# A change to a kernel

A Trainium2 kernel in raw Bass. Each change is traced through the code before it is run; then its result is given, and at the end why.

## The inputs

From the reference program:

~~~python
kernel_name = 'mk_adj_resnorm_d4_adj_r2_76e7c8'
~~~

The reference program's inputs, by name, type and shape:

~~~text
x: float32 [2048, 128]
adj: float32 [2048, 2048]
L0_gnn_W1: float32 [64, 128]
L0_gnn_W2: float32 [64, 64]
L0_gnn_W3: float32 [64, 128]
L0_gnn_U1: float32 [2, 128, 128]
L0_gnn_U2: float32 [2, 128, 128]
L0_gnn_ln_g: float32 [128]
L0_gnn_ln_b: float32 [128]
L1_gnn_gat_W: float32 [3, 128, 128]
L1_gnn_gat_a: float32 [3, 256, 1]
L1_gnn_edge_Wih: float32 [384, 128]
L1_gnn_edge_Whh: float32 [384, 128]
L1_gnn_edge_bih: float32 [384]
L1_gnn_edge_bhh: float32 [384]
L1_gnn_node_Wih: float32 [384, 128]
L1_gnn_node_Whh: float32 [384, 128]
L1_gnn_node_bih: float32 [384]
L1_gnn_node_bhh: float32 [384]
L2_gnn_W: float32 [128, 128]
L2_gnn_b: float32 [128]
L3_gnn_W: float32 [128, 128]
L3_gnn_B: float32 [128]
~~~

## The kernel

This version passes the check below. Parts that the changes do not touch are left out, as marked.

~~~python
import concourse.bass as bass
from concourse import mybir
from contextlib import ExitStack, contextmanager
F32 = mybir.dt.float32
BF16 = mybir.dt.bfloat16
I32 = mybir.dt.int32
ALU = mybir.AluOpType
ACT = mybir.ActivationFunctionType
AX = mybir.AxisListType
P = 128
N = 2048
D = 128
T = N // P
HEADS = 3
DA = 64
STEPS = 2
HALF = T // 2
TOP_P = 0.9
# ... lines 19 to 24 stand in the diff
ACT_TILES = 6
DVE_TILES = T - ACT_TILES
SEARCH = 18
assert RANGE_BITS == LAST_STEP * 2 ** SEARCH and N * 2.0 ** -16 < 1 - TOP_P
class Steps:
    def __init__(self, eng, sem):
        self.eng, self.sem, self.base, self.n = eng, sem, 0, 0
    def mark(self, ins):
        ins.then_inc(self.sem, 1)
        self.n += 1
    def wait(self):
        self.eng.wait_ge(self.sem, self.base + self.n)
    def link(self, ins):
        self.mark(ins)
        self.wait()
    @contextmanager
    def loop(self, start, end, per):
        base, n = self.base, self.n
        with self.eng.Fori(start, end) as i:
            self.base, self.n = (i - start if start else i) * per + (base + n), 0
            yield i
            assert self.n == per, (self.n, per)
        self.base, self.n = base, n + (end - start) * per
def build(nc, x, adj, adj_t, adj_diag, w1t, w2t, w3t, u1t, u2t, ln_g, ln_b, gat_w, gat_wt, gat_a,
          gru_w, gru_b, l2_w, l2_b, l3_w, l3_b, out):
    ctx = ExitStack()
    with ctx:
        def sb(name, shape, dt=F32):
            return ctx.enter_context(nc.sbuf_tensor(name, shape, dt))
        def sem(name):
            return ctx.enter_context(nc.semaphore(name))
        arena = sb("arena", [P, 49184])
        def at(word, *shape):
            n = 1
            for s in shape:
                n *= s
            v = arena[:, word:word + n]
            if len(shape) == 2:
                v = v.rearrange("p (a b) -> p a b", b=shape[1])
            if len(shape) == 3:
                v = v.rearrange("p (a b c) -> p a b c", b=shape[1], c=shape[2])
            return v
        def at16(word, *shape):
            n = 1
            for s in shape:
                n *= s
            v = arena[:, word:word + n // 2].bitcast(BF16)
            if len(shape) == 2:
                v = v.rearrange("p (a b) -> p a b", b=shape[1])
            return v
# ... lines 75 to 90 left out
        ln_out = h
        h_t = at(2048, N)
        hw = at(7168, T, HEADS * D)
# ... lines 94 to 108 stand in the diff
        sup_t = at(41984, N)
        edge_out, node_out = at(7168, T, D), at(9216, T, D)
        rz = [at(11264, 2 * D), at(11520, 2 * D)]
        cand = [at(11776, D), at(11904, D)]
        tanhed = [at(12032, D), at(12160, D)]
        diff = at(12288, D)
# ... lines 115 to 124 stand in the diff
        g_row, b_row = sb("g_row", [P, D]), sb("b_row", [P, D])
        ga, gw = sb("ga", [P, 2 * HEADS]), sb("gw", [P, HEADS * D])
        gwt = at(46080, HEADS, D)
        w_l2, w_l3 = sb("w_l2", [P, D]), sb("w_l3", [P, D])
        b_l2, b_l3 = sb("b_l2", [P, D]), sb("b_l3", [1, D])
        def stat(name, n=T, dt=F32):
            return sb(name, [P, n], dt)
        diag = stat("diag")
        neg_max, mass_all, target = stat("neg_max"), stat("mass_all"), stat("target")
        low, trial, high = stat("low"), stat("trial", dt=I32), stat("high", dt=I32)
        low_i = stat("low_i", dt=I32)
        mass, over, under, mass_high = stat("mass"), stat("over"), stat("under", dt=I32), stat("mass_high")
        step_size = stat("step_size", 1)
        neg_trial, excess, signs = [stat(c, ACT_TILES) for c in ("neg_trial", "excess", "signs")]
        room = stat("room")
        row_sum, row_inv = stat("row_sum"), stat("row_inv")
# ... lines 141 to 151 stand in the diff
        w_in, x_in_sem, gat_in, gru_in, out_done = sem("w_in"), sem("x_in_sem"), sem("gat_in"), sem("gru_in"), sem("out_done")
        consts = sem("consts")
        v_steps, p_steps = sem("v_steps"), sem("p_steps")
        node_rows = sem("node_rows")
        turned_ps, turned_sb = sem("turned_ps"), sem("turned_sb")
        q1_ps, q1_sb, q_ps, q_sb, k_ps, k_sb = [sem(n) for n in ("q1_ps", "q1_sb", "q_ps", "q_sb", "k_ps", "k_sb")]
        q_staged, logits, row_max, exp_slots = sem("q_staged"), sem("logits"), sem("row_max"), sem("exp_slots")
        chunk_in = [sem("chunk_in0"), sem("chunk_in1")]
        r_slots, r_ps = sem("r_slots"), sem("r_ps")
        dropped, kept_ready, half_ps, half_sb = sem("dropped"), sem("kept_ready"), sem("half_ps"), sem("half_sb")
        a_ps, a_slots = sem("a_ps"), sem("a_slots")
        u_ps, z_done = sem("u_ps"), sem("z_done")
        searched, trials, act_mass = sem("searched"), sem("trials"), sem("act_mass")
        a_steps = sem("a_steps")
# ... lines 166 to 178 stand in the diff
        y_ready, yT_ps, yT_sb = sem("y_ready"), sem("yT_ps"), sem("yT_sb")
        c2_in = [sem("c2_in0"), sem("c2_in1")]
        a2_ps, a2_sb, o2_ps, o2_sb = sem("a2_ps"), sem("a2_sb"), sem("o2_ps"), sem("o2_sb")
# ... lines 182 to 188 stand in the diff
        def _(sp):
            for dst, src in ((xa[:, :, 0:D], x), (xf[:, :, 0:D], x), (z, x), (w1[:, :], w1t), (w2[:, :], w2t),
                             (w3[:, :], w3t), (u1[:, :, :], u1t), (u2[:, :, :], u2t), (g_row[:, :], ln_g),
                             (b_row[:, :], ln_b), (ga[:, :], gat_a), (w_l2[:, :], l2_w), (w_l3[:, :], l3_w),
                             (b_l2[:, :], l2_b), (b_l3[:, :], l3_b), (diag[:, :], adj_diag)):
                sp.dma_start(dst, src).then_inc(w_in, 16)
            sp.dma_start(gw[:, :], gat_w).then_inc(gat_in, 16)
            def stream(src, dst, loaded, used, uses, before=0):
                for b in range(2):
                    sp.dma_start(dst[b], src[b]).then_inc(loaded[b], 16)
                with sp.Fori(1, T // 2) as i:
                    for b in range(2):
                        for u, (per, base) in zip(used, uses):
                            sp.wait_ge(u, (i * 2 + (b - 1)) * per + base)
                        sp.dma_start(dst[b], src[bass.ds(i * 2 + b, 1)].rearrange("a p t c -> p (a t) c")
                                     ).then_inc(loaded[b], 16)
            for n in range(STEPS):
                if n:
                    sp.wait_ge(a_ps, T * n)
                stream(adj_t, chunk0, chunk_in, [r_ps], [(1, T * n)])
            sp.wait_ge(z_done, STEPS)
# ... lines 210 to 237 stand in the diff
        @block.tensor
        def _(pe):
            def turn(dst, src, done):
                for t in range(T):
                    mm = nc.tensor.transpose(dst[:, P * t:P * t + P], src[:, t, 0:D], ident[:, :])
                mm.then_inc(done, 1)
            pe.wait_ge(consts, 3)
            pe.wait_ge(w_in, 16 * W_LOADS)
            turn(wide[0], xa, turned_ps)
            for n in range(STEPS):
                pe.wait_ge(turned_sb, 1 + 2 * n)
                for c in range(4):
                    mm = nc.tensor.matmul(wide[1][:, 512 * c:512 * c + 512], w1[:, :], xa_t[:, 512 * c:512 * c + 512], start=True, stop=True)
                mm.then_inc(q1_ps, 1)
# ... lines 252 to 254 left out
                for c in range(4):
                    mm = nc.tensor.matmul(wide[0][:, 512 * c:512 * c + 512], w2[:, :], t1_t[:, 512 * c:512 * c + 512], start=True, stop=True)
                mm.then_inc(q_ps, 1)
                for c in range(4):
                    mm = nc.tensor.matmul(wide[1][:, 512 * c:512 * c + 512], w3[:, :], xa_t[:, 512 * c:512 * c + 512], start=True, stop=True)
# ... lines 260 to 262 left out
                with pe.Fori(0, T // 2) as i:
                    for b in range(2):
                        pe.wait_ge(q_staged, i * 2 + (T * n + b + 1))
                        pe.wait_ge(exp_slots, i * 2 + (T * n + b + 1))
                        for c in range(4):
                            mm = nc.tensor.matmul(wide[b][:, 512 * c:512 * c + 512], q_block[b][:, :],
# ... lines 269 to 271 left out
                with pe.Fori(0, T // 2) as i:
                    for b in range(2):
                        pe.wait_ge(chunk_in[b], i * 16 + (16 * (T // 2) * n + 16))
                        pe.wait_ge(r_slots, i * 2 + (T * n + b + 1))
                        for j in range(T):
                            mm = nc.tensor.matmul(bank(b, D + 1), chunk0[b][:, j, :], xf[:, j, :], start=(j == 0), stop=(j == T - 1))
                        mm.then_inc(r_ps, 1)
                pe.wait_ge(r_slots, T * (n + 1) + 2)
                with pe.Fori(0, T // 2) as i:
                    for b in range(2):
                        pe.wait_ge(kept_ready, i * 2 + (T * n + b + 2))
                        pe.wait_ge(a_slots, i * 2 + (T * n + b + 1))
                        for s in range(2):
                            for j in range(HALF):
                                k = HALF * s + j
                                mm = nc.tensor.transpose(wide[0][:, P * k:P * k + P], kept[b][:, P * k:P * k + P], ident[:, :])
                            mm.then_inc(half_ps, 1)
                        for s in range(2):
                            pe.wait_ge(half_sb, i * 4 + (2 * T * n + 2 * b + s + 1))
                            for j in range(HALF):
                                k = HALF * s + j
                                mm = nc.tensor.matmul(bank(4 + b, D + 1), kept_t[s][:, j, :], xa[:, k, :], start=(k == 0), stop=(k == T - 1))
                        mm.then_inc(a_ps, 1)
                pe.wait_ge(node_rows, n + 1)
                turn(wide[0], xf, turned_ps)
                turn(wide[1], xa, turned_ps)
                pe.wait_ge(turned_sb, 3 + 2 * n)
                for t in range(T):
                    nc.tensor.matmul(wide[0][:, P * t:P * t + P], xf_t[:, P * t:P * t + P], u1[:, n, :], start=True, stop=False)
                    mm = nc.tensor.matmul(wide[0][:, P * t:P * t + P], xa_t[:, P * t:P * t + P], u2[:, n, :], start=False, stop=True)
                mm.then_inc(u_ps, 1)
# ... lines 303 to 320 stand in the diff
            pe.wait_ge(gat_in, 32)
            for k in range(HEADS):
                mm = nc.tensor.matmul(wide[1][:, 2 * k:2 * k + 2], gwt[:, k, :], ga[:, 2 * k:2 * k + 2], start=True, stop=True)
            mm.then_inc(u12_ps, 1)
            pe.wait_ge(u12_rep, 1)
            pe.wait_ge(hT_sb, 1)
            for r in range(2 * HEADS):
# ... lines 328 to 330 left out
                for c in range(4):
                    cs = slice(512 * c, 512 * c + 512)
                    nc.tensor.matmul(wide[r % 2][:, cs], u_rep[:, 2 * k, :], pm_t[s][:, cs], start=True, stop=False)
                    mm = nc.tensor.matmul(wide[r % 2][:, cs], u_rep[:, 2 * k + 1, :], pm_t[1 - s][:, cs], start=False, stop=True)
                mm.then_inc(e_ps, 1)
            pe.wait_ge(e_copied, 2 * HEADS)
            for t in range(T):
                if t >= 8:
# ... lines 339 to 364 stand in the diff
                    pe.wait_ge(gru_slots, n + 1)
                    ps = bank(n % 4, 4 * D)
                    ts = slice(P * t, P * t + P)
                    nc.tensor.matmul(ps, ones[0:2, :], gru_bs[0:2, c, :], start=True, stop=False)
                    nc.tensor.matmul(ps[:, 0:3 * D], gates_t[:, ts], gru_ws[:, 2 * c, :], start=False, stop=False)
                    nc.tensor.matmul(ps[:, 0:2 * D], h_t[:, ts], gru_ws[:, 2 * c + 1, 0:2 * D], start=False, stop=False)
                    nc.tensor.matmul(ps[:, 3 * D:4 * D], h_t[:, ts], gru_ws[:, 2 * c + 1, 2 * D:3 * D], start=False, stop=True).then_inc(gru_ps, 1)
            pe.wait_ge(y_ready, 1)
            turn(wide[1], y, yT_ps)
            with pe.Fori(0, T // 2) as i:
                for b in range(2):
                    pe.wait_ge(c2_in[b], i * 16 + 16)
                    pe.wait_ge(a2_sb, i * 2 + (b + 1))
                    for j in range(T):
                        mm = nc.tensor.matmul(bank(b, P), y[:, j, :], chunk[b][:, j, :], start=(j == 0), stop=(j == T - 1))
                    mm.then_inc(a2_ps, 1)
            pe.wait_ge(a2_sb, T + 2)
            for t in range(T):
                mm = nc.tensor.matmul(wide[0][:, P * t:P * t + P], z_t[:, P * t:P * t + P], w_l2[:, :], start=True, stop=True)
            mm.then_inc(o2_ps, 1)
            pe.wait_ge(layer_in, 3)
            turn(wide[0], h, xT_ps)
            pe.wait_ge(xT_sb, 1)
            for t in range(T):
                nc.tensor.matmul(wide[1][:, P * t:P * t + P], x3_t[:, P * t:P * t + P], w_l3[:, :], start=True, stop=False)
                mm = nc.tensor.matmul(wide[1][:, P * t:P * t + P], ones[0:1, :], b_l3[0:1, :], start=False, stop=True)
            mm.then_inc(msg_ps, 1)
# ... lines 392 to 405 stand in the diff
            act.sem_inc(exp_slots, 2)
            act.sem_inc(r_slots, 2)
            act.sem_inc(a_slots, 2)
            act.wait_ge(turned_ps, 1)
            copy(xa_t, wide[0][:, :]).then_inc(turned_sb, 1)
            for n in range(STEPS):
                act.wait_ge(q1_ps, n + 1)
                copy(t1_t, wide[1][:, :]).then_inc(q1_sb, 1)
                act.wait_ge(q_ps, n + 1)
                copy(q_t, wide[0][:, :]).then_inc(q_sb, 1)
                act.wait_ge(k_ps, n + 1)
                copy(k_t, wide[1][:, :]).then_inc(k_sb, 1)
# ... lines 418 to 445 left out
                with act.Fori(0, T // 2) as i:
                    for b in range(2):
                        for s in range(2):
                            act.wait_ge(half_ps, i * 4 + (2 * T * n + 2 * b + s + 1))
                            copy(kept_t[s], wide[0][:, 1024 * s:1024 * s + 1024]).then_inc(half_sb, 1)
                        act.wait_ge(a_ps, i * 2 + (T * n + b + 1))
                        copy(probs[:, bass.ds(i * 2 + b, 1), 0:D + 1], bank(4 + b, D + 1)).then_inc(a_slots, 1)
                act.wait_ge(turned_ps, 2 + 2 * n)
                copy(xf_t, wide[0][:, :]).then_inc(turned_sb, 1)
                act.wait_ge(turned_ps, 3 + 2 * n)
                copy(xa_t, wide[1][:, :]).then_inc(turned_sb, 1)
            def root(k):
                act.wait_ge(var_ready, k + 1)
                nc.scalar.activation(s_sd[:, :], s_var[:, :], ACT.Sqrt).then_inc(sd_ready, 1)
# ... lines 460 to 472 stand in the diff
                act.wait_ge(e_ps, r + 1)
                copy(e_rows[:, r, :], wide[r % 2][:, :]).then_inc(e_copied, 1)
            for t in range(T):
                act.wait_ge(hw_ps, t + 1)
                copy(hw[:, t, :], bank(t % 8, HEADS * D)).then_inc(hw_sb, 1)
# ... lines 478 to 490 stand in the diff
                act.wait_ge(gru_ps, n + 1)
                if n >= 2:
                    act.wait_ge(gru_slots, n + 3)
                nc.scalar.activation(rz[b], ps[:, 0:2 * D], ACT.Sigmoid).then_inc(gru_rz, 1)
# ... lines 495 to 500 left out
            copy(y_t, wide[1][:, :]).then_inc(yT_sb, 1)
            root(3)
            act.wait_ge(xT_ps, 1)
            copy(x3_t, wide[0][:, :]).then_inc(xT_sb, 1)
# ... lines 505 to 528 stand in the diff
            pool.sem_inc(kept_ready, 1)
            pool.memset(ident[:, :], 0.0).then_inc(p_steps, 1)
# ... lines 531 to 533 left out
            pool.memset(not_ident[:, :], 1.0).then_inc(p_steps, 1)
            pool.wait_ge(p_steps, 2)
            pool.affine_select(out=not_ident[:, :], in_=not_ident[:, :], compare_op=ALU.not_equal, fill=0.0, base=0,
# ... lines 537 to 542 stand in the diff
                with pool.Fori(0, T // 2) as i:
                    for b in range(2):
                        pool.wait_ge(dropped, i * 2 + (T * n + b + 1))
                        pool.wait_ge(a_slots, i * 2 + (T * n + b + 1))
# ... lines 547 to 577 stand in the diff
        @block.vector
        def _(dve):
            st = Steps(dve, v_steps)
            v = nc.vector
            link = st.link
            def over_cols(s):
                return s[:, :].rearrange("p (t o) -> p t o", o=1).to_broadcast([P, T, D])
            def rows(a):
                return a.rearrange("p a n -> p (a n)")
            dve.wait_ge(w_in, 16 * W_LOADS)
            for n in range(STEPS):
# ... lines 589 to 647 left out
                sums = probs[:, :, D:D + 1].rearrange("p t o -> p (t o)")
# ... lines 649 to 673 left out
            dve.wait_ge(z_done, STEPS)
            layer_norm(0, z, z)
            link(v.tensor_tensor(z, z, g_row[:, :].rearrange("p (o d) -> p o d", o=1).to_broadcast([P, T, D]), ALU.mult))
            link(v.tensor_tensor(z, z, b_row[:, :].rearrange("p (o d) -> p o d", o=1).to_broadcast([P, T, D]), ALU.add))
            dve.wait_ge(x_in_sem, 16)
            link(v.tensor_tensor(z, z, x_in, ALU.add))
            layer_norm(1, z, h, layer_in)
            dve.wait_ge(layer_in, 1)
            link(v.tensor_copy(h3[0], h))
            link(v.tensor_tensor(split_rest, h, h3[0], ALU.subtract))
# ... lines 684 to 747 stand in the diff
                with st.loop(0, T // 4, 12) as i:
                    for q in range(4):
                        n = i * 4 + (T * c + q + 1)
                        b, ps = q % 2, bank(q, 4 * D)
                        t = bass.ds(i * 4 + q, 1)
                        dve.wait_ge(gru_rz, n)
                        link(v.tensor_tensor(cand[b], rz[b][:, 0:D], ps[:, 3 * D:4 * D], ALU.mult))
                        v.tensor_tensor(cand[b], cand[b], ps[:, 2 * D:3 * D], ALU.add).then_inc(gru_cand, 1)
# ... lines 756 to 758 left out
                        v.tensor_tensor(rows(dst[:, t, :]), diff, tanhed[b], ALU.add).then_inc(gru_slots, 1)
# ... lines 760 to 765 left out
            v.tensor_scalar(s_var[:, :], row_sum[:, :], 1.0, None, ALU.add).then_inc(deg_ready, 1)
# ... lines 767 to 770 left out
            v.tensor_tensor(y, h, over_cols(d_inv), ALU.mult).then_inc(y_ready, 1)
            dve.wait_ge(yT_sb, 1)
            with dve.Fori(0, T // 2) as i:
                for b in range(2):
                    cs = bass.ds(i * (2 * P) + P * b, P)
                    dve.wait_ge(a2_ps, i * 2 + (b + 1))
                    v.tensor_tensor(z_t[:, cs], bank(b, P), y_t[:, cs], ALU.add).then_inc(a2_sb, 1)
            dve.wait_ge(o2_ps, 1)
            link(v.tensor_tensor(l2_out, wide[0][:, :].rearrange("p (t d) -> p t d", d=D), over_cols(d_inv), ALU.mult))
# ... lines 780 to 806 stand in the diff
def lay_out(i):
    import numpy as np
    a = {k: np.asarray(v) for k, v in i.items()}
    adj = a["adj"]
    gru = [a[f"L1_gnn_{k}_{w}"].T for k in ("edge", "node") for w in ("Wih", "Whh")]
    zero = np.zeros(D, np.float32)
    bias = []
# ... lines 814 to 848 left out
~~~

## The check

Each version is built for the chip and then run in the instruction-level simulator with its race detector on. The run must end, and the outputs must be finite and agree with the reference within bounds. A version can fail by a data race, a semaphore race, a deadlock, NaN or inf, wrong values, a read of memory that it has not written, or a refusal by the build. The simulator fills memory that was never written with NaN and refuses most reads of bytes that still belong to an earlier tile.

## Change 1, to the kernel above

~~~diff
--- before.py
+++ after.py
@@ -19,6 +19,7 @@
 BIG = 9.0e15
 EPS = 1e-5
 ALPHA = 0.2
+TINY = 1e-18
 ONE_BITS = 127 * 2 ** 23
 RANGE_BITS = 2 ** 27
 LAST_STEP = 512
@@ -94,15 +95,19 @@
         h3 = [at16(4096 + 1024 * k, T, D) for k in range(3)]
         split_rest = at(7168, T, D)
         e_rows = at(13312, 2 * HEADS, N)
-        mask = [[at16(13312 + 1024 * (2 * b + s), T, P) for s in range(2)] for b in range(2)]
+        mask = [at16(13312 + 2048 * b, T, 2 * P) for b in range(2)]
+        guess = [at(17408, N), at(19456, N)]
+        quot = [at(21504, N), at(23552, N)]
         ns_t = at(25600, N)
         pm_t = [at(27648, N), at(29696, N)]
         u_rep = at(44032, 2 * HEADS, P)
-        chunk = [at(31744, T, P), at(33792, T, P)]
-        row = [at(35840, N), at(0, N)]
+        chunk4 = [at(31744 + 2048 * b, T, P) for b in range(4)]
+        size = [at(39936, N), at(41984, N)]
+        chunk = chunk4[0:2]
+        row = at(35840, N)
         support = at(4096, T, D)
         turned = [at(27648, T, P), at(29696, T, P)]
-        scores = [[at(37888 + 2048 * (2 * b + s), N) for s in range(2)] for b in range(2)]
+        scores = [[at(w + 2048 * m, N) for m in range(2)] for w in (37888, 41984, 0)]
         no_edge = [at16(46080, N), at16(6144, N)]
         gru_ws = at(37888, 4, 3 * D)
         gru_bs = at(39424, 2, 4 * D)
@@ -115,10 +120,7 @@
         y, y_t, z_t = at(7168, T, D), at(9216, N), at(11264, N)
         l2_out = at(13312, T, D)
         x3_t, msg = at(7168, N), at(9216, T, D)
-        recip = [at(13312, N), at(15360, N)]
-        sens = [at(17408, N), at(19456, N)]
-        weight = [at(25600, T, P), at(27648, T, P)]
-        l3_out = at(4096 + 7168, T, D)
+        l3_out, diag_msg = at(11264, T, D), at(13312, T, D)
         ident, not_ident, ones = sb("ident", [P, P]), sb("not_ident", [P, P]), sb("ones", [2, P])
         w1, w2, w3 = sb("w1", [P, P]), sb("w2", [P, P]), sb("w3", [P, P])
         u1, u2 = sb("u1", [P, STEPS, D]), sb("u2", [P, STEPS, D])
@@ -141,11 +143,13 @@
         q_block = [sb(f"q_block{b}", [P, P]) for b in range(2)]
         s_sum, s_mean, s_var, s_sd, s_inv, s_new = [stat("ln_" + c) for c in ("sum", "mean", "var", "sd", "inv", "new")]
         u12 = stat("u12", 2 * HEADS)
-        top = [[stat(f"top{b}{s}", 1) for s in range(2)] for b in range(2)]
-        neg_top = [stat(f"neg_top{b}", 1) for b in range(2)]
-        denom = [[stat(f"denom{b}{s}", 1) for s in range(2)] for b in range(2)]
+        top = [[stat(f"top{b}{m}", 1) for m in range(2)] for b in range(3)]
+        neg_top = [stat(f"neg_top{b}", 1) for b in range(3)]
+        denom = [[stat(f"denom{b}{m}", 1) for m in range(2)] for b in range(3)]
         denom_all, denom_inv = stat("denom_all", 2 * HEADS), stat("denom_inv", 1)
-        d_inv, minus_one = stat("d_inv"), stat("minus_one", 1)
+        near_diag, diag_safe = stat("near_diag"), stat("diag_safe")
+        d_inv, minus_one, tiny = stat("d_inv"), stat("minus_one", 1), stat("tiny", 1)
+        near_dram = nc.dram_tensor("near_weights", (T, P, T, P), F32, kind="Internal").ap()
         wide = [ctx.enter_context(nc.psum_tensor(f"wide{b}", [P, N], F32)) for b in range(2)]
         def bank(b, n):
             return wide[b // 4][:, 512 * (b % 4):512 * (b % 4) + n]
@@ -166,13 +170,17 @@
         var_ready, sd_ready = sem("var_ready"), sem("sd_ready")
         layer_in = sem("layer_in")
         h_split = sem("h_split")
+        c4_in = [sem(f"c4_in{b}") for b in range(4)]
+        guess_ready, resid_ready, quot_slots, sens_ready, cut_done = [sem(c) for c in ("guess_ready", "resid_ready", "quot_slots", "sens_ready", "cut_done")]
+        near_out = [sem("near_out0"), sem("near_out1")]
+        diag_inv, diag_sens = sem("diag_inv"), sem("diag_sens")
         no_diag, masks, p1_ps, p1_slots = sem("no_diag"), sem("masks"), sem("p1_ps"), sem("p1_slots")
         hT_ps, hT_sb = sem("hT_ps"), sem("hT_sb")
         u12_ps, u12_rep, e_ps, e_copied, e_done = sem("u12_ps"), sem("u12_rep"), sem("e_ps"), sem("e_copied"), sem("e_done")
         hw_ps, hw_sb = sem("hw_ps"), sem("hw_sb")
-        row_in = [sem("row_in0"), sem("row_in1")]
+        row_in = sem("row_in")
         g_chunk_in = [sem("g_chunk_in0"), sem("g_chunk_in1")]
-        g_diag, edges, g_scores, g_exp, g_sum = sem("g_diag"), sem("edges"), sem("g_scores"), sem("g_exp"), sem("g_sum")
+        row_ready, chunk_ready, edges, g_scores, g_exp, g_sum = sem("row_ready"), sem("chunk_ready"), sem("edges"), sem("g_scores"), sem("g_exp"), sem("g_sum")
         g_turned, g_mult, g_ps, g_used = sem("g_turned"), sem("g_mult"), sem("g_ps"), sem("g_used")
         sup_done, gT_ps, gT_sb = sem("sup_done"), sem("gT_ps"), sem("gT_sb")
         gru_ps, gru_rz, gru_cand, gru_tanh, gru_slots = sem("gru_ps"), sem("gru_rz"), sem("gru_cand"), sem("gru_tanh"), sem("gru_slots")
@@ -182,7 +190,7 @@
         deg_ready, deg_sd = sem("deg_ready"), sem("deg_sd")
         xT_ps, xT_sb, msg_ps, msg_sb = sem("xT_ps"), sem("xT_sb"), sem("msg_ps"), sem("msg_sb")
         c3_in = [sem("c3_in0"), sem("c3_in1")]
-        inv3, square3, sens3, weight_slots, o3_ps, o3_slots = [sem(n) for n in ("inv3", "square3", "sens3", "weight_slots", "o3_ps", "o3_slots")]
+        o3_ps, o3_slots = sem("o3_ps"), sem("o3_slots")
         block = ctx.enter_context(nc.Block())
         W_LOADS = 16
         @block.sync
@@ -210,28 +218,42 @@
             sp.dma_start(x_in, x).then_inc(x_in_sem, 16)
             sp.wait_ge(layer_in, 1)
             sp.dma_start(gwt, gat_wt).then_inc(gat_in, 16)
-            stream(adj_t, chunk, chunk_in, [p1_ps], [(1, 0)])
+            for b in range(4):
+                sp.dma_start(chunk4[b], adj_t[b]).then_inc(c4_in[b], 16)
+            def near_and_next(i, b, more):
+                sp.wait_ge(cut_done, i * 4 + (b + 1))
+                sp.dma_start(near_dram[bass.ds(i * 4 + b, 1)].rearrange("a p t c -> p (a t c)"), quot[b % 2]).then_inc(near_out[b % 2], 16)
+                if more:
+                    sp.wait_ge(p1_ps, i * 4 + (b + 1))
+                    sp.dma_start(chunk4[b], adj_t[bass.ds(i * 4 + (b + 4), 1)].rearrange("a p t c -> p (a t) c")).then_inc(c4_in[b], 16)
+            with sp.Fori(0, T // 4 - 1) as i:
+                for b in range(4):
+                    near_and_next(i, b, True)
+            for b in range(4):
+                near_and_next(T // 4 - 1, b, False)
             sp.wait_ge(p1_ps, T)
             sp.wait_ge(hw_sb, T)
-            rows2d = adj
+            sp.dma_start(row, adj[0]).then_inc(row_in, 16)
             for b in range(2):
-                sp.dma_start(row[b], rows2d[b]).then_inc(row_in[b], 16)
                 sp.dma_start(chunk[b], adj_t[b]).then_inc(g_chunk_in[b], 16)
-            with sp.Fori(1, T // 2) as i:
+            with sp.Fori(0, T // 2 - 1) as i:
                 for b in range(2):
-                    sp.wait_ge(edges, i * 2 + (b - 1))
-                    sp.dma_start(row[b], rows2d[bass.ds(i * 2 + b, 1)].rearrange("a p c -> p (a c)")
-                                 ).then_inc(row_in[b], 16)
-                    sp.wait_ge(g_mult, (i * 2 + (b - 1)) * HEADS)
-                    sp.dma_start(chunk[b], adj_t[bass.ds(i * 2 + b, 1)].rearrange("a p t c -> p (a t) c")
+                    sp.wait_ge(edges, i * 2 + (b + 1))
+                    sp.dma_start(row, adj[bass.ds(i * 2 + (b + 1), 1)].rearrange("a p c -> p (a c)")).then_inc(row_in, 16)
+                    sp.wait_ge(g_mult, i * (2 * HEADS) + (b + 1) * HEADS)
+                    sp.dma_start(chunk[b], adj_t[bass.ds(i * 2 + (b + 2), 1)].rearrange("a p t c -> p (a t) c")
                                  ).then_inc(g_chunk_in[b], 16)
+            sp.wait_ge(edges, T - 1)
+            sp.dma_start(row, adj[T - 1]).then_inc(row_in, 16)
             sp.wait_ge(g_turned, T * HEADS)
             sp.dma_start(gru_ws, gru_w).then_inc(gru_in, 16)
             sp.dma_start(gru_bs[0:2], gru_b).then_inc(gru_in, 16)
             sp.wait_ge(g_mult, T * HEADS)
             stream(adj_t, chunk, c2_in, [a2_ps], [(1, 0)])
             sp.wait_ge(a2_ps, T)
-            stream(adj_t, chunk, c3_in, [weight_slots], [(1, 2)])
+            for b in range(2):
+                sp.wait_ge(near_out[b], 16 * (T // 2))
+            stream(near_dram, chunk, c3_in, [o3_ps], [(1, 0)])
             sp.wait_ge(layer_in, 4)
             sp.dma_start(out, h).then_inc(out_done, 16)
             sp.wait_ge(out_done, 16)
@@ -303,18 +325,18 @@
             pe.wait_ge(layer_in, 1)
             pe.wait_ge(z_done, STEPS)
             pe.wait_ge(h_split, 1)
-            with pe.Fori(0, T // 2) as i:
-                for b in range(2):
-                    pe.wait_ge(no_diag, i * 2 + (b + 1))
-                    pe.wait_ge(p1_slots, i * 2 + (b + 1))
+            with pe.Fori(0, T // 4) as i:
+                for b4 in range(4):
+                    b = b4 % 2
+                    pe.wait_ge(no_diag, i * 4 + (b4 + 1))
+                    pe.wait_ge(p1_slots, i * 4 + (b4 + 1))
                     for j in range(T):
-                        nc.tensor.matmul(bank(b, P), h[:, j, :], chunk[b][:, j, :], start=(j == 0), stop=(j == T - 1))
-                    pe.wait_ge(masks, i * 2 + (b + 1))
-                    for s in range(2):
-                        for part in range(3):
-                            for j in range(T):
-                                mm = nc.tensor.matmul(bank(b, 3 * P)[:, P * (s + 1):P * (s + 2)], h3[part][:, j, :], mask[b][s][:, j, :],
-                                                      start=(part == 0 and j == 0), stop=(part == 2 and j == T - 1))
+                        nc.tensor.matmul(bank(b, P), h[:, j, :], chunk4[b4][:, j, :], start=(j == 0), stop=(j == T - 1))
+                    pe.wait_ge(masks, i * 4 + (b4 + 1))
+                    for part in range(3):
+                        for j in range(T):
+                            mm = nc.tensor.matmul(bank(b, 3 * P)[:, P:3 * P], h3[part][:, j, :], mask[b][:, j, :],
+                                                  start=(part == 0 and j == 0), stop=(part == 2 and j == T - 1))
                     mm.then_inc(p1_ps, 1)
             pe.wait_ge(p1_slots, T + 2)
             turn(wide[0], h, hT_ps)
@@ -339,26 +361,39 @@
                     pe.wait_ge(hw_sb, t - 7)
                 nc.tensor.matmul(bank(t % 8, HEADS * D), h_t[:, P * t:P * t + P], gw[:, :], start=True, stop=True).then_inc(hw_ps, 1)
             pe.wait_ge(hw_sb, T)
-            def attention(i, b, k):
-                g = i * (2 * HEADS) + (HEADS * b + k)
-                s = (HEADS * b + k) % 2
-                pe.wait_ge(g_sum, g + 1)
+            def turn_head(i, g):
+                s = g % 3
+                pe.wait_ge(g_sum, i * (2 * HEADS) + (g + 1))
                 for j in range(T):
                     mm = nc.tensor.transpose(wide[0][:, P * j:P * j + P], scores[s][0][:, P * j:P * j + P], ident[:, :])
                 mm.then_inc(g_turned, 1)
-                pe.wait_ge(g_mult, g + 1)
-                pe.wait_ge(g_used, g + 1)
+            def multiply_head(i, g):
+                pe.wait_ge(g_mult, i * (2 * HEADS) + (g + 1))
+                pe.wait_ge(g_used, i * (2 * HEADS) + (g + 1))
+                k = g % HEADS
                 for j in range(T):
-                    mm = nc.tensor.matmul(bank(4 + s, D), turned[s][:, j, :], hw[:, j, D * k:D * k + D], start=(j == 0), stop=(j == T - 1))
+                    mm = nc.tensor.matmul(bank(4 + g % 2, D), turned[g % 2][:, j, :], hw[:, j, D * k:D * k + D], start=(j == 0), stop=(j == T - 1))
                 mm.then_inc(g_ps, 1)
-            with pe.Fori(0, T // 2) as i:
-                for b in range(2):
-                    for k in range(HEADS):
-                        attention(i, b, k)
+            def turn_after(i, g):
+                pe.wait_ge(g_mult, i * (2 * HEADS) + g)
+                turn_head(i, g)
+            turn_head(0, 0)
+            for g in range(1, 2 * HEADS):
+                turn_after(0, g)
+                multiply_head(0, g - 1)
+            with pe.Fori(1, T // 2) as i:
+                for g in range(2 * HEADS):
+                    turn_after(i, g)
+                    if g:
+                        multiply_head(i, g - 1)
+                    else:
+                        multiply_head(i - 1, 2 * HEADS - 1)
+            multiply_head(T // 2 - 1, 2 * HEADS - 1)
             pe.wait_ge(sup_done, 1)
             turn(wide[0], support, gT_ps)
+            turn(wide[1], h, gT_ps)
             pe.wait_ge(gru_in, 32)
-            pe.wait_ge(gT_sb, 1)
+            pe.wait_ge(gT_sb, 2)
             for c, gates_t in enumerate((ns_t, sup_t)):
                 for t in range(T):
                     n = T * c + t
@@ -392,14 +427,16 @@
             pe.wait_ge(msg_sb, 1)
             with pe.Fori(0, T // 2) as i:
                 for b in range(2):
-                    pe.wait_ge(weight_slots, i * 2 + (b + 3))
+                    pe.wait_ge(c3_in[b], i * 16 + 16)
                     pe.wait_ge(o3_slots, i * 2 + (b + 1))
                     for j in range(T):
-                        mm = nc.tensor.matmul(bank(b, D), weight[b][:, j, :], msg[:, j, :], start=(j == 0), stop=(j == T - 1))
+                        mm = nc.tensor.matmul(bank(b, D), chunk[b][:, j, :], msg[:, j, :], start=(j == 0), stop=(j == T - 1))
                     mm.then_inc(o3_ps, 1)
         @block.scalar
         def _(act):
             copy = nc.scalar.copy
+            def flat(a):
+                return a.rearrange("p t c -> p (t c)")
             ast = Steps(act, a_steps)
             act.sem_inc(a_steps, 1)
             ast.n = 1
@@ -460,13 +497,43 @@
             root(0)
             root(1)
             act.sem_inc(p1_slots, 2)
-            with act.Fori(0, T // 2) as i:
-                for b in range(2):
-                    act.wait_ge(p1_ps, i * 2 + (b + 1))
-                    cs = bass.ds(i * (2 * P) + P * b, P)
-                    copy(ns_t[:, cs], bank(b, P))
-                    copy(pm_t[0][:, cs], bank(b, 2 * P)[:, P:2 * P])
-                    copy(pm_t[1][:, cs], bank(b, 3 * P)[:, 2 * P:3 * P]).then_inc(p1_slots, 1)
+            act.wait_ge(diag_inv, 1)
+            ast.link(nc.scalar.activation(near_diag[:, :], near_diag[:, :], ACT.Square, bias=minus_one[:, :]))
+            nc.scalar.activation(near_diag[:, :], near_diag[:, :], ACT.Exp, scale=-2.0).then_inc(diag_sens, 1)
+            def inverse(i, b4):
+                b = b4 % 2
+                act.wait_ge(no_diag, i * 4 + (b4 + 1))
+                act.wait_ge(quot_slots, i * 4 + (b4 + 1))
+                ast.link(nc.scalar.activation(size[b], flat(chunk4[b4]), ACT.Abs))
+                ast.link(nc.scalar.activation(guess[b], size[b], ACT.Ln, bias=tiny[:, :]))
+                nc.scalar.activation(guess[b], guess[b], ACT.Exp, scale=-1.0).then_inc(guess_ready, 1)
+            def decay(i, b4):
+                b = b4 % 2
+                act.wait_ge(quot_slots, i * 4 + (b4 + 3))
+                ast.link(nc.scalar.activation(quot[b], quot[b], ACT.Square))
+                nc.scalar.activation(quot[b], quot[b], ACT.Exp, scale=-2.0).then_inc(sens_ready, 1)
+            def sums(i, b4):
+                b = b4 % 2
+                act.wait_ge(p1_ps, i * 4 + (b4 + 1))
+                cs = bass.ds(i * (4 * P) + P * b4, P)
+                copy(ns_t[:, cs], bank(b, P))
+                copy(pm_t[0][:, cs], bank(b, 2 * P)[:, P:2 * P])
+                copy(pm_t[1][:, cs], bank(b, 3 * P)[:, 2 * P:3 * P]).then_inc(p1_slots, 1)
+            inverse(0, 0)
+            for b4 in range(1, 4):
+                inverse(0, b4)
+                decay(0, b4 - 1)
+                sums(0, b4 - 1)
+            with ast.loop(1, T // 4, 12) as i:
+                for b4 in range(4):
+                    inverse(i, b4)
+                    for f in (decay, sums):
+                        if b4:
+                            f(i, b4 - 1)
+                        else:
+                            f(i - 1, 3)
+            decay(T // 4 - 1, 3)
+            sums(T // 4 - 1, 3)
             act.wait_ge(hT_ps, 1)
             copy(h_t, wide[0][:, :]).then_inc(hT_sb, 1)
             for r in range(2 * HEADS):
@@ -478,13 +545,15 @@
             with act.Fori(0, T // 2) as i:
                 for b in range(2):
                     for k in range(HEADS):
-                        s = (HEADS * b + k) % 2
+                        s = (HEADS * b + k) % 3
                         act.wait_ge(g_scores, i * (2 * HEADS) + (HEADS * b + k + 1))
                         for m in range(2):
                             nc.scalar.activation(scores[s][m], scores[s][m], ACT.Exp, bias=neg_top[s][:, :],
                                                  accum_out=denom[s][m][:, :]).then_inc(g_exp, 1)
             act.wait_ge(gT_ps, 1)
             copy(sup_t, wide[0][:, :]).then_inc(gT_sb, 1)
+            act.wait_ge(gT_ps, 2)
+            copy(h_t, wide[1][:, :]).then_inc(gT_sb, 1)
             act.sem_inc(gru_slots, 4)
             for n in range(2 * T):
                 b, ps = n % 2, bank(n % 4, 4 * D)
@@ -505,24 +574,10 @@
             act.wait_ge(msg_ps, 1)
             copy(msg, wide[1][:, :]).then_inc(msg_sb, 1)
             act.sem_inc(o3_slots, 2)
-            def sensitivity(i, b, lag):
-                t = i * 2 + b
-                act.wait_ge(inv3, t + 1)
-                nc.scalar.activation(recip[b], recip[b], ACT.Square, bias=minus_one[:, :]).then_inc(square3, 1)
-                act.wait_ge(square3, t + 1)
-                act.wait_ge(weight_slots, t + 1)
-                nc.scalar.activation(sens[b], recip[b], ACT.Exp, scale=-2.0).then_inc(sens3, 1)
-                if lag:
-                    message_sum(i * 2 + (b - 1), 1 - b)
-            def message_sum(t, b):
-                act.wait_ge(o3_ps, t + 1)
-                copy(l3_out[:, bass.ds(t, 1), :], bank(b, D)).then_inc(o3_slots, 1)
-            sensitivity(0, 0, False)
-            sensitivity(0, 1, True)
-            with act.Fori(1, T // 2) as i:
+            with act.Fori(0, T // 2) as i:
                 for b in range(2):
-                    sensitivity(i, b, True)
-            message_sum(T - 1, 1)
+                    act.wait_ge(o3_ps, i * 2 + (b + 1))
+                    copy(l3_out[:, bass.ds(i * 2 + b, 1), :], bank(b, D)).then_inc(o3_slots, 1)
             root(4)
         @block.gpsimd
         def _(pool):
@@ -537,6 +592,7 @@
                                pattern=[[-1, P]], channel_multiplier=1).then_inc(consts, 1)
             pool.memset(ones[:, :], 1.0)
             pool.memset(minus_one[:, :], -1.0)
+            pool.memset(tiny[:, :], TINY)
             pool.memset(xa[:, :, D:D + 1], 1.0)
             pool.memset(xf[:, :, D:D + 1], 1.0).then_inc(consts, 1)
             for n in range(STEPS):
@@ -547,31 +603,47 @@
                         nc.gpsimd.tensor_tensor(kept[b], probs[:, bass.ds(i * 2 + b, 1), :].rearrange("p a n -> p (a n)"), csum,
                                                 ALU.subtract).then_inc(kept_ready, 1)
             pool.wait_ge(consts, 3)
-            with pool.Fori(0, T // 2) as i:
-                for b in range(2):
-                    pool.wait_ge(chunk_in[b], i * 16 + (16 * (T // 2) * STEPS + 16))
-                    d = chunk[b][:, bass.ds(i * 2 + b, 1), :]
-                    nc.gpsimd.tensor_tensor(d, d, not_ident[:, :].rearrange("p (a c) -> p a c", a=1), ALU.mult).then_inc(no_diag, 1)
-            def g_no_diag(i, b):
-                t = i * 2 + b
-                pool.wait_ge(row_in[b], i * 16 + 16)
-                d = row[b][:, bass.ds(i * (2 * P) + P * b, P)]
-                nc.gpsimd.tensor_tensor(d, d, not_ident[:, :], ALU.mult).then_inc(g_diag, 1)
+            def cleared(i, b4):
+                pool.wait_ge(c4_in[b4], i * 16 + 16)
+                d = chunk4[b4][:, bass.ds(i * 4 + b4, 1), :]
+                nc.gpsimd.tensor_tensor(d, d, not_ident[:, :].rearrange("p (a c) -> p a c", a=1), ALU.mult).then_inc(no_diag, 1)
+            def residual(i, b4):
+                pool.wait_ge(guess_ready, i * 4 + (b4 + 1))
+                nc.gpsimd.tensor_tensor(size[b4 % 2], size[b4 % 2], guess[b4 % 2], ALU.mult).then_inc(resid_ready, 1)
+            cleared(0, 0)
+            with pool.Fori(0, T // 4 - 1) as i:
+                for b4 in range(4):
+                    if b4 < 3:
+                        cleared(i, b4 + 1)
+                    else:
+                        cleared(i + 1, 0)
+                    residual(i, b4)
+            for b4 in range(4):
+                if b4 < 3:
+                    cleared(T // 4 - 1, b4 + 1)
+                residual(T // 4 - 1, b4)
+            def row_cleared(i, b):
+                pool.wait_ge(row_in, i * 32 + (16 * b + 16))
+                d = row[:, bass.ds(i * (2 * P) + P * b, P)]
+                nc.gpsimd.tensor_tensor(d, d, not_ident[:, :], ALU.mult).then_inc(row_ready, 1)
+            def chunk_cleared(i, b):
                 pool.wait_ge(g_chunk_in[b], i * 16 + 16)
-                d = chunk[b][:, bass.ds(t, 1), :]
-                nc.gpsimd.tensor_tensor(d, d, not_ident[:, :].rearrange("p (a c) -> p a c", a=1), ALU.mult).then_inc(g_diag, 1)
+                d = chunk[b][:, bass.ds(i * 2 + b, 1), :]
+                nc.gpsimd.tensor_tensor(d, d, not_ident[:, :].rearrange("p (a c) -> p a c", a=1), ALU.mult).then_inc(chunk_ready, 1)
             def g_sums(i, last):
                 for b in range(2):
                     for k in range(HEADS):
-                        g, s = HEADS * b + k, (HEADS * b + k) % 2
+                        g, s = HEADS * b + k, (HEADS * b + k) % 3
                         pool.wait_ge(g_exp, i * (4 * HEADS) + 2 * (g + 1))
                         nc.gpsimd.tensor_tensor(denom_all[:, g:g + 1], denom[s][0][:, :], denom[s][1][:, :], ALU.add)
                         nc.gpsimd.tensor_tensor(scores[s][0], scores[s][0], scores[s][1], ALU.add).then_inc(g_sum, 1)
+                        if k == 0:
+                            chunk_cleared(i, b)
                         if k == 1 and b == 0:
-                            g_no_diag(i, 1)
+                            row_cleared(i, 1)
                         if k == 1 and b == 1 and not last:
-                            g_no_diag(i + 1, 0)
-            g_no_diag(0, 0)
+                            row_cleared(i + 1, 0)
+            row_cleared(0, 0)
             with pool.Fori(0, T // 2 - 1) as i:
                 g_sums(i, False)
             g_sums(T // 2 - 1, True)
@@ -684,64 +756,95 @@
             link(v.tensor_copy(h3[1], split_rest))
             link(v.tensor_tensor(split_rest, split_rest, h3[1], ALU.subtract))
             v.tensor_copy(h3[2], split_rest).then_inc(h_split, 1)
-            with dve.Fori(0, T // 2) as i:
-                for b in range(2):
-                    dve.wait_ge(no_diag, i * 2 + (b + 1))
-                    dve.wait_ge(p1_slots, i * 2 + (b + 1))
-                    v.tensor_scalar(mask[b][0], chunk[b], 0.0, None, ALU.is_gt)
-                    v.tensor_scalar(mask[b][1], chunk[b], 0.0, None, ALU.is_lt).then_inc(masks, 1)
+            link(v.scalar_tensor_tensor(out=diag_safe[:, :], in0=diag[:, :], scalar=0.0, in1=diag[:, :], op0=ALU.is_equal, op1=ALU.add))
+            v.reciprocal(near_diag[:, :], diag_safe[:, :]).then_inc(diag_inv, 1)
+            dve.wait_ge(diag_sens, 1)
+            link(v.scalar_tensor_tensor(out=near_diag[:, :], in0=diag_safe[:, :], scalar=1.0, in1=near_diag[:, :], op0=ALU.is_lt, op1=ALU.mult))
+            dve.sem_inc(quot_slots, 2)
+            def signs_of(i, b4):
+                dve.wait_ge(no_diag, i * 4 + (b4 + 1))
+                dve.wait_ge(p1_slots, i * 4 + (b4 + 1))
+                v.tensor_scalar(mask[b4 % 2][:, :, 0:P], chunk4[b4], 0.0, None, ALU.is_gt)
+                v.tensor_scalar(mask[b4 % 2][:, :, P:2 * P], chunk4[b4], 0.0, None, ALU.is_lt).then_inc(masks, 1)
+            def quotient(i, b4, first=False):
+                b = b4 % 2
+                dve.wait_ge(guess_ready, i * 4 + (b4 + 1))
+                if not first:
+                    dve.wait_ge(near_out[b], i * 32 + 16 * (b4 // 2))
+                link(v.scalar_tensor_tensor(out=quot[b], in0=chunk4[b4].rearrange("p t c -> p (t c)"), scalar=1.0, in1=guess[b],
+                                            op0=ALU.subtract, op1=ALU.mult))
+                dve.wait_ge(resid_ready, i * 4 + (b4 + 1))
+                v.scalar_tensor_tensor(out=quot[b], in0=size[b], scalar=2.0, in1=quot[b], op0=ALU.subtract, op1=ALU.mult).then_inc(quot_slots, 1)
+            def cutoff(i, b4):
+                b = b4 % 2
+                dve.wait_ge(sens_ready, i * 4 + (b4 + 1))
+                v.scalar_tensor_tensor(out=quot[b], in0=chunk4[b4].rearrange("p t c -> p (t c)"), scalar=1.0, in1=quot[b],
+                                       op0=ALU.is_lt, op1=ALU.mult).then_inc(cut_done, 1)
+            for b4 in range(4):
+                signs_of(0, b4)
+                quotient(0, b4, first=b4 < 2)
+                if b4:
+                    cutoff(0, b4 - 1)
+            with st.loop(1, T // 4, 4) as i:
+                for b4 in range(4):
+                    signs_of(i, b4)
+                    quotient(i, b4)
+                    if b4:
+                        cutoff(i, b4 - 1)
+                    else:
+                        cutoff(i - 1, 3)
+            cutoff(T // 4 - 1, 3)
             dve.wait_ge(u12_ps, 1)
             link(v.tensor_copy(u12[:, :], wide[1][:, 0:2 * HEADS]))
             v.tensor_copy(u_rep, u12[:, :].rearrange("p (r o) -> p r o", o=1).to_broadcast([P, 2 * HEADS, P])).then_inc(u12_rep, 1)
             for r in range(2 * HEADS):
                 dve.wait_ge(e_copied, r + 1)
                 link(v.scalar_tensor_tensor(out=e_rows[:, r, :], in0=e_rows[:, r, :], scalar=ALPHA, in1=e_rows[:, r, :], op0=ALU.mult, op1=ALU.max))
-            def masked(i, b, k):
-                g = HEADS * b + k
-                s = g % 2
+            def masked(i, g):
+                k, s = g % HEADS, g % 3
                 if k == 0:
-                    dve.wait_ge(g_diag, i * 4 + (2 * b + 1))
-                    v.tensor_scalar(no_edge[0], row[b], 0.0, -BIG, ALU.is_le, ALU.mult)
-                    link(v.tensor_scalar(no_edge[1], row[b], 0.0, -BIG, ALU.is_ge, ALU.mult))
+                    dve.wait_ge(row_ready, i * 2 + (g // HEADS + 1))
+                    st.mark(v.tensor_scalar(no_edge[0], row, 0.0, -BIG, ALU.is_le, ALU.mult))
+                    link(v.tensor_scalar(no_edge[1], row, 0.0, -BIG, ALU.is_ge, ALU.mult))
                     v.sem_inc(edges, 1)
                 for m in range(2):
-                    ins = v.tensor_tensor_reduce(scores[s][m], no_edge[m], e_rows[:, 2 * k + m, :], 1.0, -3.0e38, ALU.add, ALU.max, top[s][m][:, :])
-                link(ins)
+                    st.mark(v.tensor_tensor_reduce(scores[s][m], no_edge[m], e_rows[:, 2 * k + m, :], 1.0, -3.0e38, ALU.add, ALU.max, top[s][m][:, :]))
+                st.wait()
                 link(v.tensor_tensor(top[s][0][:, :], top[s][0][:, :], top[s][1][:, :], ALU.max))
                 v.tensor_scalar(neg_top[s][:, :], top[s][0][:, :], -1.0, None, ALU.mult).then_inc(g_scores, 1)
-            def weighted(i, b, k):
-                g = HEADS * b + k
-                if k == 0:
-                    dve.wait_ge(g_diag, i * 4 + (2 * b + 2))
+            def weighted(i, g):
+                b = g // HEADS
+                if g % HEADS == 0:
+                    dve.wait_ge(chunk_ready, i * 2 + (b + 1))
                 dve.wait_ge(g_turned, i * (2 * HEADS) + (g + 1))
                 v.tensor_tensor(turned[g % 2], wide[0][:, :].rearrange("p (t c) -> p t c", c=P), chunk[b], ALU.mult).then_inc(g_mult, 1)
-            def normalised(i, b, k):
-                g = HEADS * b + k
+            def normalised(i, g):
                 dve.wait_ge(g_ps, i * (2 * HEADS) + (g + 1))
                 dve.wait_ge(g_used, i * (2 * HEADS) + (g + 2))
                 link(v.reciprocal(denom_inv[:, :], denom_all[:, g:g + 1]))
-                dst, ps = rows(support[:, bass.ds(i * 2 + b, 1), :]), bank(4 + g % 2, D)
-                if k == 0:
+                dst, ps = rows(support[:, bass.ds(i * 2 + g // HEADS, 1), :]), bank(4 + g % 2, D)
+                if g % HEADS == 0:
                     v.tensor_scalar(dst, ps, denom_inv[:, 0:1], None, ALU.mult).then_inc(g_used, 1)
                 else:
                     v.scalar_tensor_tensor(out=dst, in0=ps, scalar=denom_inv[:, 0:1], in1=dst, op0=ALU.mult, op1=ALU.add).then_inc(g_used, 1)
             def before(i, g):
-                return (i, g // HEADS, g % HEADS) if g >= 0 else (i - 1, (g + 2 * HEADS) // HEADS, g % HEADS)
+                return (i, g) if g >= 0 else (i - 1, g + 2 * HEADS)
             dve.sem_inc(g_used, 2)
             for g in range(2 * HEADS):
-                masked(0, g // HEADS, g % HEADS)
-                if g >= 1:
-                    weighted(*before(0, g - 1))
+                masked(0, g)
                 if g >= 2:
-                    normalised(*before(0, g - 2))
-            with st.loop(1, T // 2, 6 * HEADS + 2) as i:
+                    weighted(0, g - 2)
+                if g >= 3:
+                    normalised(0, g - 3)
+            with st.loop(1, T // 2, 8 * HEADS + 4) as i:
                 for g in range(2 * HEADS):
-                    masked(i, g // HEADS, g % HEADS)
-                    weighted(*before(i, g - 1))
-                    normalised(*before(i, g - 2))
-            weighted(T // 2 - 1, 1, HEADS - 1)
-            normalised(T // 2 - 1, 1, HEADS - 2)
-            normalised(T // 2 - 1, 1, HEADS - 1)
+                    masked(i, g)
+                    weighted(*before(i, g - 2))
+                    normalised(*before(i, g - 3))
+            for g in (2 * HEADS - 2, 2 * HEADS - 1, 2 * HEADS):
+                if g < 2 * HEADS:
+                    weighted(T // 2 - 1, g)
+                normalised(T // 2 - 1, g - 1)
             dve.wait_ge(g_used, T * HEADS + 2)
             v.tensor_scalar(support, support, 1.0 / HEADS, None, ALU.mult).then_inc(sup_done, 1)
             for c, dst in enumerate((edge_out, node_out)):
@@ -780,27 +883,11 @@
             link(v.tensor_tensor(l2_out, l2_out, b_l2[:, :].rearrange("p (o d) -> p o d", o=1).to_broadcast([P, T, D]), ALU.add))
             link(v.scalar_tensor_tensor(out=rows(l2_out), in0=rows(l2_out), scalar=0.0, in1=rows(h), op0=ALU.max, op1=ALU.add))
             layer_norm(3, l2_out, h, layer_in)
-            dve.sem_inc(weight_slots, 2)
-            def inverse(i, b):
-                dve.wait_ge(c3_in[b], i * 16 + 16)
-                r = chunk[b].rearrange("p t c -> p (t c)")
-                link(v.scalar_tensor_tensor(out=r, in0=r, scalar=0.0, in1=r, op0=ALU.is_equal, op1=ALU.add))
-                v.reciprocal(recip[b], r).then_inc(inv3, 1)
-            def cut(t, b):
-                dve.wait_ge(sens3, t + 1)
-                dve.wait_ge(o3_slots, t + 1)
-                v.scalar_tensor_tensor(out=weight[b].rearrange("p t c -> p (t c)"), in0=chunk[b].rearrange("p t c -> p (t c)"),
-                                       scalar=1.0, in1=sens[b], op0=ALU.is_lt, op1=ALU.mult).then_inc(weight_slots, 1)
-            inverse(0, 0)
-            inverse(0, 1)
-            cut(0, 0)
-            with st.loop(1, T // 2, 2) as i:
-                for b in range(2):
-                    inverse(i, b)
-                    cut(i * 2 + (b - 1), 1 - b)
-            cut(T - 1, 1)
+            dve.wait_ge(msg_sb, 1)
+            link(v.tensor_tensor(diag_msg, msg, over_cols(near_diag), ALU.mult))
+            link(v.tensor_tensor(diag_msg, diag_msg, h, ALU.add))
             dve.wait_ge(o3_slots, T + 2)
-            link(v.tensor_tensor(l3_out, l3_out, h, ALU.add))
+            link(v.tensor_tensor(l3_out, l3_out, diag_msg, ALU.add))
             layer_norm(4, l3_out, h, layer_in)
 _INS = ["x", "adj", "adj_t", "adj_diag", "w1t", "w2t", "w3t", "u1t", "u2t", "ln_g", "ln_b", "gat_w", "gat_wt", "gat_a",
         "gru_w", "gru_b", "l2_w", "l2_b", "l3_w", "l3_b"]
~~~

### Trace

1. The diff in order.
 - Constants and layout: adds `TINY`. `mask` becomes two combined tiles. New tiles are `guess`, `quot`, `chunk4` and `size`, with one `row` and three `scores` pairs. `l3_out` and `diag_msg` move.
 - Stats and DRAM: three `top`/`neg_top`/`denom` sets, `near_diag`, `diag_safe`, `tiny`, and DRAM `near_dram`.
 - Semaphores: adds `c4_in`, `guess_ready`, `resid_ready`, `quot_slots`, `sens_ready`, `cut_done`, `near_out`, `row_ready` and `chunk_ready`.
 - SP: four-deep chunk stream, stores of `quot` to `near_dram`, one-row attention stream, last stream from `near_dram`.
 - PE: one 256-column mask matmul, turn and multiply staggered, second `gT_ps` turn, last matmul reads `chunk`.
 - ACT: `inverse`, `decay`, `sums`; second `gT_sb` copy.
 - Pool: `cleared`, `residual`, `row_cleared`, `chunk_cleared`.
 - DVE: diagonal weights, `signs_of`, `quotient`, `cutoff`, lags of 2 and 3 in attention, final `diag_msg`.

2. Layout in words. `mask` 13312–17408, `guess` 17408–21504, `quot[0]` 21504–23552, `quot[1]` 23552–25600, `chunk4` 31744–39936, `size` 39936–44032. All of `mask`, `guess` and `quot` lie under `e_rows`, 13312 + 6·2048 = 25600, so `e_rows[:, 4, :]` is exactly `quot[0]` and `e_rows[:, 5, :]` exactly `quot[1]`. `scores[1]` is 41984–46080 over `u_rep`; `scores[2]` is 0–4096 over `h_t`.

3. Does the mask/chunk pipeline block? `quot_slots` starts at 2. For t=0 `inverse` needs 1, `decay(0)` needs 3, given by `quotient(0)`. For t=6 `inverse` needs 7, that is `quotient(4)`, done earlier on DVE. `signs_of(6)` needs `p1_slots` 7, so `sums(4)`, which ACT issues after `inverse(5)` and `decay(4)`. `cutoff(5)` needs `decay(5)`, which follows `inverse(6)`, needing only `quotient(4)`. Every need points backwards, so no cycle. At t=15, `decay` and `sums` run after the loop and `cutoff(3, 3)` closes.

4. Is `chunk4[b]` reloaded too early? SP waits `cut_done` t+1 and `p1_ps` t+1. PE's read ends at `p1_ps`, the DVE reads at `cut_done`, and ACT's `Abs` precedes `guess_ready`, which `quotient` awaited. Closed.

5. Is `quot[b]` rewritten before its store has read it? `dve.wait_ge(near_out[b], i * 32 + 16 * (b4 // 2))`: t=2 wants 16, t=4 wants 32, t=15 wants 112 on `near_out[1]`, meaning the seven stores of t=1..13. Closed for reuse inside the loop. The eighth store on each semaphore (t=14 from `quot[0]`, t=15 from `quot[1]`) brings it to 128; that value is awaited only by SP's `sp.wait_ge(near_out[b], 16 * (T // 2))` just before the last stream.

6. What next writes those words? ACT: `copy(e_rows[:, r, :], wide[r % 2][:, :]).then_inc(e_copied, 1)` with r=4 and r=5. Is there a path from the t=14 and t=15 stores to it?
 - ACT itself: after `sums(T // 4 - 1, 3)` it waits `hT_ps` 1, then `e_ps` r+1. Neither comes from SP.
 - PE before `e_ps`: `p1_slots` T+2, the turn of `h`, `gat_in` 32 (both DMAs issued before the stores), `u12_rep`, `hT_sb`. Lines 328–330 are left out, but they sit in unchanged text that passed before `near_out` existed, so they cannot name it.
 - DVE before `u12_rep`: `cutoff` 15 and `u12_ps`. `cut_done` 16 is what starts the t=15 store, not what ends it.
 - SP after the stores waits `p1_ps` and `hw_sb`; it signals nothing that ACT awaits before r=4.
 So the stores read 21504–25600 while nothing orders ACT's writes after them. The Trainium skill's DMA page says the ordering an author has is the completion semaphore, and a DMA's start shows nothing about its data. DVE's in-place leaky step on `e_rows` afterwards is equally unordered.

7. Could elapsed time hide it? Several PE matmul groups and four ACT copies pass before r=4, so the bytes may well come out right, but the check has a race detector and there is no edge. Finding: an unordered read by DMA against ACT writes, on both `quot` tiles.

8. Attention lags. `masked(g)` rewrites `scores[g % 3]`, last read by PE's turn of g-3; DVE ran `weighted(g-3)`, which waits that `g_turned`, one step earlier. `turned[h % 2]` is rewritten by `weighted(h)` after `normalised(h-2)` waited `g_ps`. `wide[0]` is rewritten after `g_mult` g. Links per loop trip: 6·3 + 2·2 + 6 = 28 = `8 * HEADS + 4`. `scores[2]` over `h_t` follows `hw_sb` T through `row_in`, and `h_t` is made again under `gT_sb` 2. All close.

9. Row stream: `row` for t+1 is loaded after `edges` t+1, one in flight on `row_in`; rows 1..14 in the loop, 15 after it. `chunk` reload waits `g_mult` 3(t+1). Closed.

10. Numbers. For a=0: `guess` ≈ 1e18, residual 0, `quot` = (−1e18)(−2) = 2e18, square 4e36 finite, exp gives 0. For others `quot` = (a−1)·g·(|a|g−2) ≈ (1−a)/|a|, whose square equals (1/a−1)². The cleared diagonal gives 0 and `near_diag` restores it. ACT loop links: 4·3 = 12; DVE: 4. Both agree.

11. Tail: the `near_dram` read follows 128 on both `near_out`. `l3_out` 11264–13312 replaces `z_t` after `o2_ps`. `diag_msg` is written after `msg_sb`. These close.

12. Weighing: counts, arithmetic and slots hold. The one open place is step 6, present on every schedule because no semaphore path exists. The forecast is a data race between the last `near_out` stores and the `e_rows` copies.

Verdict before the run: it fails with a data race (chance of passing: 10 in 100).

### Result

The version failed with a data race.

~~~text
RaceCondition: Single-core race (core 0)
WRITE(arena) without proper synchronization with prior op READ(arena) that updates near_out0 to 128, but this WRITE only waited on near_out0 >= 112. The prior op is SDMA packets on HWDGE queue of SP (qSPDynamicHW) engines 0,1,2,3,4,5,6,7,8,9,10,11,12,13,14,15 (#81 on engine 0).
Prior Instruction I-210 :  SP DMACopy wait:S[cut_done]>=15 out=[dt.float32@near_weights_set+3670016:[[2048, 128], [1, 2048]]] in=[dt.float32@arena_set+21504:[[49184, 128], [1, 2048]]] queue=qSPDynamicHW mode=Copy oob_is_err=True cce_op=AluOpType.bypass single_packet=False ant_dge_precooked=True  update:S[near_out0]+=16
Current Instruction I-2976 : ACT TensorCopy wait:S[e_ps]>=5 out=[dt.float32@arena_set+21504:[[49184, 128], [1, 2048]]] in=[dt.float32@wide0_set:[[2048, 128], [1, 2048]]]  update:S[e_copied]++1
~~~

## Trying a fix

Step 6 found this fault: I-210 stores `quot[0]` at word 21504 and takes `near_out0` to 128, while I-2976 copies `e_rows[:, 4, :]` there on `e_ps` 5. ACT must await that store's full count; the same slip at r=5 needs `near_out[1]`.

~~~diff
--- before.py
+++ after.py
@@ -539,4 +539,6 @@
             for r in range(2 * HEADS):
                 act.wait_ge(e_ps, r + 1)
+                if r >= 4:
+                    act.wait_ge(near_out[r - 4], 16 * (T // 2))
                 copy(e_rows[:, r, :], wide[r % 2][:, :]).then_inc(e_copied, 1)
             for t in range(T):
~~~

Each semaphore receives eight stores of 16, so 128 means that every read of that `quot` tile has ended before ACT overwrites it. DVE's leaky step follows through `e_copied`. The last stores need only `cut_done` 15 and 16, already on their way, so no cycle arises. No tile or semaphore is added. What remains is a fault in the attention or the tail, which the failing run had not reached; the traced orders there close. Chance of passing: 86 in 100.

The patched version passed the check.

The pass shows that the two waits together remove the reported race; the patched version was not run on a chip. The patch cures the fault, and each wait stands directly before the copy that reuses its tile, so rows 0 to 3 may still overlap the last stores. No run tested either wait alone. The forecast's "need only `cut_done` 15 and 16" omits SP's program order, which puts waits up to `p1_ps` 12 first.

## Why change 1 failed

The deciding rule is from the Trainium skill's DMA page: the ordering that an author has is the completion semaphore at its full count. A wait for the count that starts a store says nothing of when its read ends.

Before the change there was no `quot` tile and no store to `near_dram`, so the `e_rows` copies had no such DMA read to follow.

The hazard is real on a chip. Whether the store would lose there was not run.

The trace in hindsight. Step 6 decided it, with the overlap from step 2 and the reuse count from step 5; these hold.

Step 7 undercounts with "four ACT copies": `copy(h_t, wide[0][:, :])` and the `e_rows` copies for r=0 to 3 make five after the `hT_ps` wait. The verdict does not hang on that.

Step 1 says that `l3_out` and `diag_msg` move, which is false: `l3_out` stood at 4096 + 7168 = 11264 before the change and stands there after it, and `diag_msg` is a new tile. Its list of added semaphores also omits `diag_inv` and `diag_sens`.

Step 3's "needing only `quotient(4)`" leaves out that `inverse(6)` also waits `no_diag` 7. That need points backwards too, through the chunk reload after `cut_done` 3 and `p1_ps` 3, so it makes no cycle.

Step 6 passed over left-out PE lines by inferring that unchanged text cannot name `near_out`; the message's own count agrees for the first pair. The pair of `quot[1]` follows from the printed lines, though no run reported it.

The pass of the patched version bears out steps 3, 4 and 8 to 11 for the simulator only. Recounted, the 28, 12 and 4 links hold.

To carry over. When a change adds a DMA store out of a tile whose words are later rewritten, under whatever name, check that the write is ordered after the completion of the last store on each semaphore, since an in-loop reuse wait need not count that store.
